# The Pool engine's loop of indirect gathers for the edge aggregation, with a filler instruction between gathers

A Trainium2 kernel in raw Bass, reviewed for correctness before it was run.

## The reference

~~~python
import numpy as np
import jax
import jax.numpy as jnp
def _softmax(x, axis=-1):
    return jax.nn.softmax(x, axis=axis)
def _gelu(x):
    return jax.nn.gelu(x, approximate=True)
def _silu(x):
    return jax.nn.silu(x)
def _sigmoid(x):
    return jax.nn.sigmoid(x)
def _layernorm(x, axis=-1, eps=1e-05):
    m = jnp.mean(x, axis=axis, keepdims=True)
    v = jnp.var(x, axis=axis, keepdims=True)
    return (x - m) / jnp.sqrt(v + eps)
def _scatter_add(tgt, idx, src, axis=0):
    return tgt.at[idx].add(src)
def _segment_sum(src, seg, n):
    return jax.ops.segment_sum(src, seg, n)
kernel_name = 'mk_gnn_ffn_d1_gnn_r8_b80fad'
def setup_inputs(seed: int=0):
    np.random.seed(seed)
    _w = jnp.asarray
    def _rec_inputs():
        import jax
        import jax.numpy as jnp
        _gk = jax.random.key(seed)
        x = -0.0003713 + 1 * jax.random.normal(jax.random.fold_in(_gk, 1), (6250, 256), jnp.float32)
        src = jax.random.randint(jax.random.fold_in(_gk, 2), (100000,), 0, 6250, jnp.int32)
        dst = jnp.minimum((6250 * jax.random.uniform(jax.random.fold_in(_gk, 3), (100000,)) ** 2.0).astype(jnp.int32), 49999)
        _o = jnp.argsort(dst, stable=True)
        src = src[_o]
        dst = dst[_o]
        return (x, src, dst)
    x, src, dst = _rec_inputs()
    def _L0_gnn_setup():
        import jax, jax.numpy as jnp
        import numpy as np
        N_NODES = 6250
        N_EDGES = 200000
        IN_FEATS = 256
        HIDDEN = 512
        OUT_FEATS = 256
        EPS = 0.0
        key = jax.random.key(seed)
        ks = jax.random.split(key, 6)
        x = jax.random.normal(ks[0], (N_NODES, IN_FEATS), dtype=jnp.float32)
        edge_row = jax.random.randint(ks[1], (N_EDGES,), 0, N_NODES, dtype=jnp.int32)
        edge_col = jax.random.randint(ks[2], (N_EDGES,), 0, N_NODES, dtype=jnp.int32)
        W1 = jax.random.uniform(ks[3], (IN_FEATS, HIDDEN), dtype=jnp.float32, minval=-1.0 / np.sqrt(IN_FEATS), maxval=1.0 / np.sqrt(IN_FEATS))
        b1 = jnp.zeros((HIDDEN,), dtype=jnp.float32)
        W2 = jax.random.uniform(ks[4], (HIDDEN, OUT_FEATS), dtype=jnp.float32, minval=-1.0 / np.sqrt(HIDDEN), maxval=1.0 / np.sqrt(HIDDEN))
        b2 = jnp.zeros((OUT_FEATS,), dtype=jnp.float32)
        return {'x': x, 'edge_row': edge_row, 'edge_col': edge_col, 'W1': W1, 'b1': b1, 'W2': W2, 'b2': b2}
    _L0_gnn_all = _L0_gnn_setup()
    _L0_gnn_in = {k: v for k, v in _L0_gnn_all.items() if k in ('W1', 'b1', 'W2', 'b2')}
    del _L0_gnn_all
    def _L0_ffn_setup():
        import jax, jax.numpy as jnp
        import numpy as np
        BN_EPS = 0.001
        def _bn(h, g, b, m, v):
            return g * (h - m) * jax.lax.rsqrt(v + BN_EPS) + b
        key = jax.random.key(seed)
        ks = jax.random.split(key, 8)
        B, F, Df = (256, 64, 256)
        E, H, D = (8, 256, 256)
        s1 = 1.0 / np.sqrt(Df)
        s2 = 1.0 / np.sqrt(H)
        return {'x': jax.random.normal(ks[0], (B, F, Df), jnp.float32), 'Wr': jax.random.normal(ks[1], (Df, E), jnp.float32) * s1, 'br': jnp.zeros((E,), jnp.float32), 'W1': jax.random.normal(ks[2], (E, Df, H), jnp.float32) * s1, 'b1': jnp.zeros((E, H), jnp.float32), 'g1': jnp.ones((E, H), jnp.float32), 'be1': jnp.zeros((E, H), jnp.float32), 'm1': jnp.zeros((E, H), jnp.float32), 'v1': jnp.ones((E, H), jnp.float32), 'W2': jax.random.normal(ks[3], (E, H, H), jnp.float32) * s2, 'b2': jnp.zeros((E, H), jnp.float32), 'g2': jnp.ones((E, H), jnp.float32), 'be2': jnp.zeros((E, H), jnp.float32), 'm2': jnp.zeros((E, H), jnp.float32), 'v2': jnp.ones((E, H), jnp.float32), 'Wo': jax.random.normal(ks[4], (E, H, D), jnp.float32) * s2, 'bo': jnp.zeros((E, D), jnp.float32)}
    _L0_ffn_all = _L0_ffn_setup()
    _L0_ffn_in = {k: v for k, v in _L0_ffn_all.items() if k in ('Wr', 'br', 'W1', 'b1', 'g1', 'be1', 'm1', 'v1', 'W2', 'b2', 'g2', 'be2', 'm2', 'v2', 'Wo', 'bo')}
    del _L0_ffn_all
    return {'x': x, 'src': src, 'dst': dst, 'L0_gnn_W1': _L0_gnn_in['W1'], 'L0_gnn_b1': _L0_gnn_in['b1'], 'L0_gnn_W2': _L0_gnn_in['W2'], 'L0_gnn_b2': _L0_gnn_in['b2'], 'L0_ffn_Wr': _L0_ffn_in['Wr'], 'L0_ffn_br': _L0_ffn_in['br'], 'L0_ffn_W1': _L0_ffn_in['W1'], 'L0_ffn_b1': _L0_ffn_in['b1'], 'L0_ffn_g1': _L0_ffn_in['g1'], 'L0_ffn_be1': _L0_ffn_in['be1'], 'L0_ffn_m1': _L0_ffn_in['m1'], 'L0_ffn_v1': _L0_ffn_in['v1'], 'L0_ffn_W2': _L0_ffn_in['W2'], 'L0_ffn_b2': _L0_ffn_in['b2'], 'L0_ffn_g2': _L0_ffn_in['g2'], 'L0_ffn_be2': _L0_ffn_in['be2'], 'L0_ffn_m2': _L0_ffn_in['m2'], 'L0_ffn_v2': _L0_ffn_in['v2'], 'L0_ffn_Wo': _L0_ffn_in['Wo'], 'L0_ffn_bo': _L0_ffn_in['bo']}
def reference(x, src, dst, L0_gnn_W1, L0_gnn_b1, L0_gnn_W2, L0_gnn_b2, L0_ffn_Wr, L0_ffn_br, L0_ffn_W1, L0_ffn_b1, L0_ffn_g1, L0_ffn_be1, L0_ffn_m1, L0_ffn_v1, L0_ffn_W2, L0_ffn_b2, L0_ffn_g2, L0_ffn_be2, L0_ffn_m2, L0_ffn_v2, L0_ffn_Wo, L0_ffn_bo):
    import jax
    import jax.numpy as jnp
    def _L0_gnn_ref(x, edge_row, edge_col, W1, b1, W2, b2):
        import jax, jax.numpy as jnp
        import numpy as np
        N_NODES = 6250
        N_EDGES = 200000
        IN_FEATS = 256
        HIDDEN = 512
        OUT_FEATS = 256
        EPS = 0.0
        agg = jax.ops.segment_sum(x[edge_col], edge_row, num_segments=N_NODES)
        h = agg + (1.0 + EPS) * x
        h = h @ W1 + b1
        out = h @ W2 + b2
        return out
    def _L0_ffn_ref(x, Wr, br, W1, b1, g1, be1, m1, v1, W2, b2, g2, be2, m2, v2, Wo, bo):
        import jax, jax.numpy as jnp
        import numpy as np
        BN_EPS = 0.001
        def _bn(h, g, b, m, v):
            return g * (h - m) * jax.lax.rsqrt(v + BN_EPS) + b
        feat = jnp.mean(x, axis=0)
        w = jax.nn.softmax(feat @ Wr + br, axis=-1)
        h = jnp.einsum('bfd,edh->bfeh', x, W1) + b1
        h = jax.nn.relu(_bn(h, g1, be1, m1, v1))
        h = jnp.einsum('bfeh,ehk->bfek', h, W2) + b2
        h = jax.nn.relu(_bn(h, g2, be2, m2, v2))
        y = jnp.einsum('bfeh,ehd->bfed', h, Wo) + bo
        return jnp.einsum('bfed,fe->bfd', y, w)
    x = x + _L0_gnn_ref(_layernorm(x, axis=-1), src, dst, L0_gnn_W1, L0_gnn_b1, L0_gnn_W2, L0_gnn_b2)
    x = x + _L0_ffn_ref(_layernorm(x, axis=-1)[None], L0_ffn_Wr, L0_ffn_br, L0_ffn_W1, L0_ffn_b1, L0_ffn_g1, L0_ffn_be1, L0_ffn_m1, L0_ffn_v1, L0_ffn_W2, L0_ffn_b2, L0_ffn_g2, L0_ffn_be2, L0_ffn_m2, L0_ffn_v2, L0_ffn_Wo, L0_ffn_bo)[0]
    return x
_drawn_inputs = setup_inputs
def setup_inputs(seed=0):
    import zlib
    import numpy as np
    out = dict(_drawn_inputs(seed))
    spreads = {'L0_gnn_b1': (0.0, 0.1),
     'L0_gnn_b2': (0.0, 0.1),
     'L0_ffn_br': (0.0, 0.398),
     'L0_ffn_b1': (0.0, 0.536),
     'L0_ffn_g1': (1.0, 0.2),
     'L0_ffn_be1': (0.0, 0.544),
     'L0_ffn_m1': (0.0, 0.526),
     'L0_ffn_v1': (1.0, 0.6),
     'L0_ffn_b2': (0.0, 0.381),
     'L0_ffn_g2': (1.0, 0.2),
     'L0_ffn_be2': (0.0, 0.4),
     'L0_ffn_m2': (0.0, 0.391),
     'L0_ffn_v2': (1.0, 0.6),
     'L0_ffn_bo': (0.0, 0.284)}
    factors = {}
    for name, (base, spread) in spreads.items():
        noise = np.random.default_rng([zlib.crc32(name.encode()), seed]).standard_normal(out[name].shape)
        drawn = base * np.exp(spread * noise) if base else spread * noise
        out[name] = jnp.asarray(drawn.astype(out[name].dtype))
    for name, factor in factors.items():
        out[name] = (out[name] * factor).astype(out[name].dtype)
    return out
~~~

## The kernel before

This version passed the check below.

Parts that the change does not touch are left out, as marked.

~~~python
import itertools
from contextlib import ExitStack
import concourse.bass as bass
from concourse import mybir
F32 = mybir.dt.float32
F16 = mybir.dt.float16
I32 = mybir.dt.int32
ALU = mybir.AluOpType
ACT = mybir.ActivationFunctionType
AX = mybir.AxisListType
ENG = mybir.EngineType
P = 128
N = 6250
D = 256
KD = D // P
HID = 512
KH = HID // P
E_EDGES = 100000
EX = 8
BINS = -(-N // P)
LAST = N - (BINS - 1) * P
NPAD = BINS * P
EP, EF = 125, 800
EDGE_ROWS = [(0, 112), (112, 13)]
SW = 1024
NBLK = SW // P
TILES = -(-E_EDGES // P)
BOUND = TILES + BINS - 1
GT = 4
GS = [1, 2, 3, 3] + [GT] * 7 + [3] * 4
G = len(GS)
FIRST = [sum(GS[:g]) for g in range(G + 1)]
NENT = BOUND
NPAIR = NENT // 2
HE = NENT // 2
EPC = 10
CHUNKS = NENT // EPC
RW = 12
assert FIRST[G] == BINS and NENT % 2 == 0 and NENT == EPC * CHUNKS
SLOTS = 18
RING = SLOTS // 2
TK_SLOT = (SLOTS * D - NENT) // D
RE = (NENT - SLOTS) // 2
# ... lines 44 to 89 left out
BITS = 13
MASK = (1 << BITS) - 1
KEYBASE = 0x20000000
PADKEY = KEYBASE | (MASK << BITS) | MASK
EPS_LN = 1e-5
EPS_BN = 1e-3
WS = 64.0
BN_NAMES = ["b1", "g1", "be1", "m1", "v1", "b2", "g2", "be2", "m2", "v2"]
def build(nc, x, src, dst, gW1, gb1, gW2, gb2, Wr, br, bn, W1, W2, Wo, bo, out):
    xn_dram = nc.dram_tensor("xn_hilo", (NPAD, 2 * D), F16, kind="Internal").ap()
    x_dram = nc.dram_tensor("x_whole_bins", (NPAD, D), F32, kind="Internal").ap()
    with ExitStack() as ctx:
        def sb(name, shape, dt):
            return ctx.enter_context(nc.sbuf_tensor(name, shape, dt))
        def ps(name, shape, dt=F32):
            return ctx.enter_context(nc.psum_tensor(name, shape, dt))
        def sem(name):
            return ctx.enter_context(nc.semaphore(name))
# ... lines 108 to 114 left out
        khalf = sb("khalf", [P, SW // 2], F32)
        idle = sb("idle", [P, 2], F32)
        srel = sb("srel", [P, NENT], F32)
        bofs = sb("bofs", [1, CHUNKS, RW], I32)
# ... lines 119 to 217 left out
        PA = ps("PA", [P, 2, 512])
        PB = ps("PB", [P, 2, 512])
        PT = ps("PT", [P, 2, 512])
        PN = ps("PN", [P, 2, D])
        PL = ps("PL", [P, 2, D])
        SHARED = (PN, PL, PT[:, 1, :].rearrange("p (a d) -> p a d", a=2))
        PQ = PT[:, 0, :]
# ... lines 225 to 231 left out
            "oh_ready", "select", "own", "nmr_ready", "max_ready", "bo_split", "ent_done", "acc_done",
            "xt_in0", "xt_in1", "xb_ready", "x2_ready", "sd_ready", "y_ready",
            "yT_done", "yhi_ready", "ylo_ready", "lg_done", "ex_ready", "w_ready", "wT_done", "wT_sb",
            "bo_done", "bo_added", "l1_done", "l2_done", "l3_done", "z1_ready", "z2_ready", "lo1_ready", "lo2_ready",
            "y3_added", "out0", "out1", "ord_ready", "mem0")}
        wst_in = [sem(f"wst_in{i}") for i in range(16)]
        gat = [sem(f"gathered{i}") for i in range(SLOTS)]
        plan = entry_plan()
        users = bank_users(plan)
        place_of = {u: i for i, u in enumerate(users)}
        third = {}
        for st in range(EX * G):
            for h in range(halves_of(st)):
                third[st, h] = len(third) + 1
        def loads_upto(g):
            return 16 * sum(GS[i] for i in range(g % 2, g + 1, 2))
        def all_thirds(x):
            return third[x, halves_of(x) - 1]
        def product(n):
            return PT[:, n % 2, :].rearrange("p (a d) -> p a d", a=2)
        def xT(n):
            if n < 3 * EX:
                return wsp32[n // EX][:, n % EX * 512:n % EX * 512 + 512].rearrange("p (k r) -> p k r", k=KD)
            return yt32[:, 1536:1536 + KD * P].rearrange("p (k r) -> p k r", k=KD)
        wst3 = zz[:].rearrange("p a b n -> p (a b n)").rearrange("p (s k n) -> p s k n", s=4, k=KD)
        wst2 = hs[:].rearrange("p a d -> p (a d)").rearrange("p (s k n) -> p s k n", s=2, k=KD)
        def place(n):
            if n >= W_FIRST:
                return 12 + (n - W_FIRST) % 4
            if n < 4:
                return n
            if n < 6:
                return 13 - n
            return (n - 6) % 8
        def stage(n):
            i = place(n)
            return (wst, wst1, wst2, wst3)[i // 4][:, i % 4, :, :]
        def uses(n):
            return sum(place(i) == place(n) for i in range(n + 1))
        def ahead(n):
            return max([i for i in range(n) if place(i) == place(n)], default=None)
        def turned(n):
            bank_ = PT[:, n % 2, :] if n < XHALF else PL[:].rearrange("p a d -> p (a d)")
            return bank_.rearrange("p (k r) -> p k r", k=KD)
        def by_pe(n):
            return n < W_SORT or n < W_FIRST and n % 2 == 1
        def place_by_pe(n):
            return sum(by_pe(i) for i in range(n + 1))
        def place_by_dve(n):
            return n + 1 - place_by_pe(n)
        def rest(n):
            i = place_by_pe(n) - 1
            return PA[:, i % 2, :].rearrange("p (a d) -> p a d", a=2)
        def twos(n):
            return range(2 * n, min(2 * n + 2, BINS))
        def bank(user):
            return SHARED[place_of[user] % len(SHARED)]
        turn_at = []
        block = ctx.enter_context(nc.Block())
        NW = 3 * EX + 1
        def piece(n):
            if n == 0:
                return Wr.rearrange("(k p) e -> p k e", p=P), EX, wrs[:, :, 0, :], wrs[:, :, 1, :]
            l, e = USED[n - 1]
            w = (W1, W2, Wo)[l]
            return w[e].rearrange("(k p) n -> p k n", p=P), D, wsp[l][:, e, :, 0, :], wsp[l][:, e, :, 1, :]
        @block.sync
        def _(sp):
            for r, n in EDGE_ROWS:
                sp.dma_start(edges[r:r + n, 0, :], src.rearrange("(p n) -> p n", p=EP)[r:r + n, :]).then_inc(
                    s["edges_in"], 16)
                sp.dma_start(edges[r:r + n, 1, :], dst.rearrange("(p n) -> p n", p=EP)[r:r + n, :]).then_inc(
                    s["edges_in"], 16)
            sp.wait_ge(s["mem0"], 1)
            for c in range(4):
                sp.dma_start(acc[:, 12 * c:12 * c + 12, :], x[12 * c * P:(12 * c + 12) * P, :].rearrange(
                    "(t p) d -> p t d", p=P)).then_inc(s["x_in"], 16)
            sp.dma_start(acc[0:LAST, BINS - 1, :], x[(BINS - 1) * P:N, :]).then_inc(s["x_in"], 16)
            sp.dma_start(gw1, gW1.rearrange("(k p) n -> p k n", p=P)).then_inc(s["gnnw_in"], 16)
            sp.dma_start(gw2, gW2.rearrange("(k p) n -> p k n", p=P)).then_inc(s["gnnw_in"], 16)
            for j, a in enumerate(bn):
                sp.dma_start(prm[:, j, :], a.rearrange("e (k p) -> (e k) p", p=P)).then_inc(s["small_in"], 16)
            for i in range(3):
                sp.dma_start(bosb[i * EX:(i + 1) * EX, :], bo).then_inc(s["small_in"], 16)
            sp.dma_start(br1[:], br.rearrange("(a n) -> a n", a=1)).then_inc(s["small_in"], 16)
            sp.dma_start(b2r[:], gb2.rearrange("(a n) -> a n", a=1)).then_inc(s["small_in"], 16)
            with nc.allow_non_contiguous_dma(reason="512 biases, once"):
                sp.dma_start(b1c[:], gb1.rearrange("(c p) -> p c", p=P)).then_inc(s["small_in"], 16)
            sp.wait_ge(s["x_in"], 16 * 5)
            for c in range(4):
                sp.dma_start(x_dram[12 * c * P:(12 * c + 12) * P, :].rearrange("(t p) d -> p t d", p=P),
                             acc[:, 12 * c:12 * c + 12, :]).then_inc(s["x_stored"], 16)
            sp.dma_start(x_dram[(BINS - 1) * P:NPAD, :], acc[:, BINS - 1, :]).then_inc(s["x_stored"], 16)
            def load_weights(pieces):
                for n in pieces:
                    w, width, _, _ = piece(n)
                    old = ahead(n)
                    if 8 <= place(n) < 12:
                        sp.wait_ge(s["turned"], 4 * 6 + 2)
                    elif place(n) >= 4 and old is None:
                        sp.wait_ge(s["sched_pe"], 6 + NBLK)
                    if old is not None:
                        sp.wait_ge(s["whi_ready"], old + 1)
                        if by_pe(old):
                            sp.wait_ge(s["wlo_ready"], place_by_pe(old))
                        else:
                            sp.wait_ge(s["wlo_dve"], place_by_dve(old))
                    sp.dma_start(stage(n)[:, :, 0:width], w).then_inc(wst_in[place(n)], 16)
            load_weights(range(4))
            for n in range(TWOS):
                w = len(twos(n))
                sp.wait_ge(s["xnhi_ready"], n + 1)
                sp.wait_ge(s["xnlo_ready"], n + 1)
                sp.dma_start(xn_dram[2 * n * P:(2 * n + w) * P, :].rearrange("(t p) d -> p t d", p=P),
                             nsx[:, 2 * (n % 4):2 * (n % 4) + w, :]).then_inc(s[f"nst_stored{n % 4}"], 16)
            load_weights(range(4, W_FIRST))
            sp.wait_ge(s["x_stored"], 16 * 5)
            sp.wait_ge(s["ord_ready"], 1)
            sp.wait_ge(s["prep_pe"], 3)
            for i in range(4):
                sp.wait_ge(s[f"nst_stored{i}"], 16 * ((TWOS - 1 - i) // 4 + 1))
            def load_x(g):
                _, b = nc.values_load_multi_w_load_instructions(
                    ordi[0:1, FIRST[g]:FIRST[g + 1]], engines=[ENG.SP], min_val=0, max_val=BINS - 1,
                    skip_runtime_bounds_check_because=IN_RANGE)
                for i in range(GS[g]):
                    sp.dma_start(xt[:, g % 2, i, :], x_dram[bass.ds(b[i] * P, P), :]).then_inc(s[f"xt_in{g % 2}"], 16)
            def store(g):
                _, b = nc.values_load_multi_w_load_instructions(
                    ordi[0:1, FIRST[g]:FIRST[g + 1]], engines=[ENG.SP], min_val=0, max_val=BINS - 1,
                    skip_runtime_bounds_check_because=IN_RANGE)
                sp.wait_ge(s["y3_added"], all_thirds(EX * g + EX - 1))
                for i in range(GS[g]):
                    sp.dma_start(out[bass.ds(b[i] * P, P), :], xt[:, g % 2, i, :]).then_inc(s[f"out{g % 2}"], 16)
            load_x(0)
            load_x(1)
            load_weights(range(W_FIRST, NW))
            for g in range(G):
                store(g)
                if g + 2 < G:
                    sp.wait_ge(s[f"out{g % 2}"], loads_upto(g))
                    load_x(g + 2)
            for g in (G - 2, G - 1):
                sp.wait_ge(s[f"out{g % 2}"], loads_upto(g))
        @block.gpsimd
        def _(pool):
            c = [0]
            def step(ins):
                c[0] += 1
                ins.then_inc(s["consts"], 1)
            pool.memset(acc[:, BINS - 1, :], 0.0).then_inc(s["mem0"], 1)
            step(pool.memset(ident[:], 0.0))
            step(pool.iota(pidx[:], pattern=[[0, 1]], base=0, channel_multiplier=1))
            step(pool.iota(iri[:], pattern=[[1, P]], base=0, channel_multiplier=0))
            step(pool.iota(pcoli[:], pattern=[[1, NBLK]], base=0, channel_multiplier=NBLK))
            step(pool.memset(ones[:], 1.0))
            step(pool.memset(epsln[:], EPS_LN))
            step(pool.memset(epsbn[:], EPS_BN))
            step(pool.memset(cnt[:], 0.0))
            step(pool.iota(cbi, pattern=[[P, BINS + 1]], base=0, channel_multiplier=0))
            step(pool.iota(iotk.bitcast(I32), pattern=[[1, NENT]], base=0, channel_multiplier=0))
            pool.wait_ge(s["consts"], 10)
            step(pool.affine_select(out=ident[:], in_=ident[:], compare_op=ALU.not_equal, fill=1.0, base=0,
                                    pattern=[[-1, P]], channel_multiplier=1))
            step(pool.tensor_copy(iota_row[:], iri[:]))
            step(pool.tensor_copy(pcol[:], pcoli[:]))
            step(pool.tensor_copy(bcol[:], pidx[:]))
            step(pool.tensor_copy(tk, iotk.bitcast(I32)))
            step(pool.tensor_copy(cbf, cbi))
            pool.wait_ge(s["consts"], 16)
            step(pool.tensor_copy(iotk, tk))
            step(pool.tensor_scalar(nid[:], ident[:], -1.0, None, ALU.mult))
            step(pool.tensor_scalar(wid[:], ident[:], WS, None, ALU.mult))
            step(pool.tensor_scalar(cntb[:], cbf, -1.0, 0.5, ALU.mult, ALU.add))
            step(pool.memset(negd[:], -1.0 / D))
            step(pool.tensor_scalar(cmat[:], ident[:], -1.0 / D, None, ALU.add))
            split = [0]
            def bias(ins):
                split[0] += 1
                ins.then_inc(s["bo_split"], 1)
                pool.wait_ge(s["bo_split"], split[0])
            high, low = nst[0:3 * EX, 2, 0:D], bolow[:]
            pool.wait_ge(s["small_in"], 16 * 16)
            bias(pool.tensor_scalar(lowrow[:, 1:2], bcol[0:3 * EX, :], 2 * EX - 0.5, None, ALU.is_gt))
            bias(pool.tensor_scalar(lowrow[:, 0:1], lowrow[:, 1:2], -1.0, 1.0, ALU.mult, ALU.add))
            bias(pool.tensor_copy(high, bosb[:]))
            bias(pool.tensor_tensor(low, bosb[:], high, ALU.subtract))
            bias(pool.tensor_scalar(low, low, lowrow[:, 1:2], None, ALU.mult))
            bias(pool.tensor_scalar(bosb[:], high, lowrow[:, 0:1], None, ALU.mult))
            bias(pool.tensor_tensor(bo3[:], bosb[:], low, ALU.add))
            for i in range(4):
                pool.wait_ge(s[f"nst_stored{i}"], 16 * ((TWOS - 1 - i) // 4 + 1))
            pool.wait_ge(s["first_ready"], 1)
            for k in range(NENT):
                if k == TK_SLOT or k == SLOTS:
                    pool.wait_ge(s["ord_ready"], 1)
                if k >= SLOTS and k % 2 == 0:
                    pool.wait_ge(s["ent_done"], k // 2 - RING + 1)
                pool.indirect_dma_start(gbuf[:, k % SLOTS, :], None, xn_dram,
                                        bass.IndirectOffsetOnAxis(dsti[:, k:k + 1], 0)).then_inc(gat[k % SLOTS], 16)
        @block.scalar
        def _(act):
            act.wait_ge(s["edges_in"], 32 * len(EDGE_ROWS))
            nc.scalar.activation(srcf[0:EP, :], edges[0:EP, 0, :], ACT.Copy).then_inc(s["srcf_ready"], 1)
            act.wait_ge(s["srcf_ready"], 1)
            act.wait_ge(s["consts"], 20)
            counted = iter(range(BINS + 1))
            def count(n):
                for b in itertools.islice(counted, n):
                    if b:
                        act.wait_ge(s["counted"], b)
                    nc.scalar.activation(junk[0:EP, :], srcf[0:EP, :], ACT.Sign, bias=cntb[0:EP, b:b + 1],
                                         accum_out=cnt[0:EP, b:b + 1]).then_inc(s["counted"], 1)
            def x_transposed(n):
                act.wait_ge(s["xT_done"], n + 1)
                r = len(twos(n)) * P
                nc.scalar.activation(xT(n), turned(n)[:, :, 0:r], ACT.Copy).then_inc(s["xT_sb"], 1)
            def prep(ins):
                ins.then_inc(s["prep_act"], 1)
            def squares(bins):
                for t in bins:
                    if t:
                        act.wait_ge(s["x_squared"], t)
                    nc.scalar.activation(junk2[:, 1, :], acc[:, t, :], ACT.Square, bias=nmean[:, t:t + 1],
                                         accum_out=sqs[:, t:t + 1]).then_inc(s["x_squared"], 1)
            def projected(n):
                act.wait_ge(s["proj_done"], n + 1)
                for i, t in enumerate(twos(n)):
                    nc.scalar.activation(acc[:, t, :], product(n)[:, i, :], ACT.Copy,
                                         scale=xrs[:, t:t + 1]).then_inc(s["acc_set"], 1)
                if n >= 4:
                    act.wait_ge(s[f"nst_stored{n % 4}"], 16 * (n // 4))
                act.wait_ge(s["acc_set"], twos(n)[-1] + 1)
                w = len(twos(n))
                nc.scalar.activation(nsx[:, 2 * (n % 4):2 * (n % 4) + w, 0:D], acc[:, 2 * n:2 * n + w, :],
                                     ACT.Copy).then_inc(s["xnhi_ready"], 1)
            def projected_low(n):
                act.wait_ge(s["xnd_done"], n + 1)
                w = len(twos(n))
                nc.scalar.activation(nsx[:, 2 * (n % 4):2 * (n % 4) + w, D:2 * D], PN[:, 0:w, :],
                                     ACT.Copy).then_inc(s["xnlo_ready"], 1)
            def weight_high(n):
                _, width, hi, _ = piece(n)
                act.wait_ge(wst_in[place(n)], 16 * uses(n))
                nc.scalar.activation(hi, stage(n)[:, :, 0:width], ACT.Copy, scale=WS).then_inc(s["whi_ready"], 1)
            def weight_low(n):
                _, width, _, lo = piece(n)
                act.wait_ge(s["wd_done"], place_by_pe(n))
                nc.scalar.activation(lo, rest(n)[:, :, 0:width], ACT.Copy).then_inc(s["wlo_ready"], 1)
            def summed(n):
                for t in twos(n):
                    if t > 2 * XHALF:
                        act.wait_ge(s["sum_done"], t - 2 * XHALF)
                    nc.scalar.activation(junk2[:, 0, :], acc[:, t, :], ACT.Copy,
                                         accum_out=sums[:, t:t + 1]).then_inc(s["sum_done"], 1)
            count(16)
            for n in range(XHALF):
                x_transposed(n)
                count(1 if n % 3 == 2 else 2)
            act.wait_ge(s["x_summed"], 1)
            nc.scalar.activation(nmean[:, 0:2 * XHALF], PL[:, 0, 0:2 * XHALF], ACT.Copy).then_inc(s["nmean_ready"], 1)
            act.wait_ge(s["small_in"], 16 * 16)
            for c in range(KH):
                prep(nc.scalar.activation(b1b[:, c, :], ones[:], ACT.Copy, scale=b1c[:, c:c + 1]))
            act.wait_ge(s["prep_pe"], 1)
            prep(nc.scalar.activation(w1T.rearrange("p c n -> p (c n)"), PT[:].rearrange("p a n -> p (a n)"), ACT.Copy))
            act.wait_ge(s["nmean_ready"], 1)
            squares(range(16))
            act.wait_ge(s["prep_pe"], 2)
            prep(nc.scalar.activation(W12[:], PN[:], ACT.Copy))
            prep(nc.scalar.activation(brb[:], PL[:, 1, 0:EX], ACT.Copy))
            nc.scalar.activation(b12[:], PL[:, 0, :], ACT.Copy).then_inc(s["b12_ready"], 1)
            squares(range(16, 2 * XHALF))
            act.wait_ge(s["x_squared"], 2 * XHALF)
            nc.scalar.activation(xsd[:, 0:2 * XHALF], sqs[:, 0:2 * XHALF], ACT.Sqrt, bias=epsln[:],
                                 scale=1.0 / D).then_inc(s["xsd_ready"], 1)
            for l in range(2):
                nc.scalar.activation(prw[:, l, 0, :], prm[:, 5 * l + 4, :], ACT.Sqrt,
                                     bias=epsbn[0:2 * EX, :]).then_inc(s["bn_sqrt"], 1)
            count(4)
            for n in range(XHALF, TWOS):
                x_transposed(n)
                summed(n)
                if n == XHALF + 3:
                    act.wait_ge(s["prep_pe"], 3)
                    prep(nc.scalar.activation(W12[:], PN[:], ACT.Copy))
                if n == 19:
                    count(6)
                if n == 20:
                    count(4)
            assert next(counted, None) is None
            act.wait_ge(s["sum_done"], BINS - 2 * XHALF)
            nc.scalar.activation(nmean[:, 2 * XHALF:], sums[:, 2 * XHALF:], ACT.Copy,
                                 scale=-1.0 / D).then_inc(s["nmean_ready"], 1)
            act.wait_ge(s["nmean_ready"], 2)
            act.wait_ge(s["x_stored"], 16 * 5)
            act.wait_ge(s["xrs_ready"], 1)
            rest_squares = iter(range(2 * XHALF, BINS))
            for n in range(TWOS):
                if n == XHALF:
                    act.wait_ge(s["xrs_ready"], 2)
                projected(n)
                if n:
                    projected_low(n - 1)
                if n == 1:
                    act.wait_ge(s["prep_pe"], 4)
                    for l in range(2):
                        prep(nc.scalar.activation(bns[:, l, :], PL[:, 1, 32 * l:32 * l + 16], ACT.Copy))
                        prep(nc.scalar.activation(bnt[:, l, :], PL[:, 1, 32 * l + 16:32 * l + 32], ACT.Copy))
                if n < 9:
                    squares(itertools.islice(rest_squares, 3))
                if n == 8:
                    act.wait_ge(s["x_squared"], BINS)
                    nc.scalar.activation(xsd[:, 2 * XHALF:], sqs[:, 2 * XHALF:], ACT.Sqrt, bias=epsln[:],
                                         scale=1.0 / D).then_inc(s["xsd_ready"], 1)
            projected_low(TWOS - 1)
            assert next(rest_squares, None) is None
            def deviation(g):
                act.wait_ge(s["var_ready"], g + 1)
                nc.scalar.activation(sd[:, 0:GS[g]], mv[:, 0:GS[g], 1], ACT.Sqrt, bias=epsln[:]).then_inc(s["sd_ready"], 1)
            def normalise(g):
                act.wait_ge(s["nmr_ready"], g + 1)
                if g:
                    act.wait_ge(s["yT_done"], halves_upto(g, -1))
                for i in range(GS[g]):
                    nc.scalar.activation(hs[:, i, :], xt[:, g % 2, i, :], ACT.Identity, bias=nmr[:, i:i + 1],
                                         scale=rstd[:, i:i + 1]).then_inc(s["y_ready"], 1)
            weight_high(0)
            for n in range(1, W_SORT):
                weight_high(n)
                weight_low(n - 1)
            weight_low(W_SORT - 1)
            lows = iter([n for n in range(W_SORT, W_FIRST) if by_pe(n)])
            for n in range(W_SORT, W_FIRST):
                weight_high(n)
                if n == W_NEXT:
                    weight_low(next(lows))
                if n >= W_NEXT and n % 2 == 0:
                    weight_low(next(lows))
            for n in lows:
                weight_low(n)
            deviation(0)
            normalise(0)
            def y_high(g, half):
                w = len(bins_of(g, half)) * P
                act.wait_ge(s["yT_done"], halves_upto(g, half))
                nc.scalar.activation(yT[:, g % 2, 0, :, 2 * half * P:2 * half * P + w], PQk[:, :, 0:w],
                                     ACT.Copy).then_inc(s["yhi_ready"], 1)
            def exps(g):
                act.wait_ge(s["max_ready"], g + 1)
                for i in range(GS[g]):
                    nc.scalar.activation(ew[:, i, :], lg[:, i, :], ACT.Exp, bias=nmx[:, i:i + 1],
                                         accum_out=es[:, i:i + 1]).then_inc(s["ex_ready"], 1)
            def weights_T(g):
                act.wait_ge(s["wT_done"], g + 1)
                nc.scalar.activation(wT[:, 0:GS[g] * P], PQ[0:3 * EX, 0:GS[g] * P], ACT.Copy).then_inc(s["wT_sb"], 1)
            def z1(x, h):
                e, w = x % EX, GS[x // EX] * P
                act.wait_ge(s["l1_done"], 2 * x + h + 1)
                if x >= 2:
                    act.wait_ge(s["l2_done"], 2 * x - 2)
                sc, sh = bns[:, 0, 2 * e + h:2 * e + h + 1], bnt[:, 0, 2 * e + h:2 * e + h + 1]
                nc.scalar.activation(h1[:, e % 2, 0, h, 0:w], PA[:, h, 0:w], ACT.Relu, bias=sh, scale=sc)
                nc.scalar.activation(PA[:, h, 0:w], PA[:, h, 0:w], ACT.Relu, bias=sh,
                                     scale=sc).then_inc(s["z1_ready"], 1)
            def z2(x, h):
                e, w = x % EX, GS[x // EX] * P
                act.wait_ge(s["l2_done"], 2 * x + h + 1)
                if x >= 2:
                    act.wait_ge(s["l3_done"], all_thirds(x - 2))
                sc, sh = bns[:, 1, 2 * e + h:2 * e + h + 1], bnt[:, 1, 2 * e + h:2 * e + h + 1]
                nc.scalar.activation(h2[:, e % 2, 0, h, 0:w], PB[:, h, 0:w], ACT.Relu, bias=sh, scale=sc)
                nc.scalar.activation(PB[:, h, 0:w], PB[:, h, 0:w], ACT.Relu, bias=sh,
                                     scale=sc).then_inc(s["z2_ready"], 1)
            for half in range(nhalf(0)):
                y_high(0, half)
            exps(0)
            for h in range(2):
                z1(0, h)
            for x in range(EX * G):
                g, e = divmod(x, EX)
                after = g + 1 < G
                two = after and nhalf(g + 1) == 2
                if after and e == 6:
                    y_high(g + 1, 0)
                if x + 1 < EX * G:
                    z1(x + 1, 0)
                if after and e == 5:
                    deviation(g + 1)
                if x + 1 < EX * G:
                    z1(x + 1, 1)
                if e == 1:
                    weights_T(g)
                z2(x, 0)
                if two and e == 6:
                    y_high(g + 1, 1)
                if after and e == 5:
                    normalise(g + 1)
                z2(x, 1)
                if after and e == 7:
                    exps(g + 1)
# ... lines 633 to 635 left out
        def _(dve):
            V = nc.vector
# ... lines 638 to 920 left out
            def statistics(g, half):
# ... lines 922 to 924 left out
                if half < nhalf(g) - 1:
                    return
                own(V.memset(idle[:, 0:1], 0.0), False)
                for i in range(GS[g]):
                    ins = V.bn_aggr(mv[:, i, :], stat[:, i, :])
                ins.then_inc(s["var_ready"], 1)
            def shift(g):
                T = GS[g]
# ... lines 933 to 942 left out
            def maxima(g):
                T = GS[g]
# ... lines 945 to 950 left out
            def router(g):
                T = GS[g]
# ... lines 953 to 956 left out
            def router_parts(g):
                T = GS[g]
# ... lines 959 to 1086 left out
        def _(pe):
            T_ = nc.tensor
# ... lines 1089 to 1414 left out
IN_RANGE = ("a bin is a sum of at most BINS - 1 ones of the schedule's masks, or the place of the one in a row "
            "of a permutation matrix, whatever the edges are")
PRO_PAIRS = 13
DUE = 5
BIAS_AT = 3
XRS_AT = {2: 8, 4: 2}
W_SORT = 4
W_NEXT = 9
PRO_AT = {"bias": 8, "rows": 8, "shift": 9, "y_T": 10, "y_low": 11}
PLACES = {0: (), 1: (2,), 2: (0, 3), 3: (0, 2, 4), 4: (0, 1, 2, 4), 5: (0, 1, 2, 3, 4)}
SCHED_B = 11
SCHED_M = SCHED_B + 9
SCHED_T = SCHED_M + 5
W_FIRST = 16
W_LATE = {0: range(16, 19), 1: range(19, 21), 2: range(21, 23), 3: range(23, 25)}
USED = sorted(itertools.product(range(3), range(EX)), key=lambda w: (w[1] + w[0] - 1, w[0]))
XHALF = 12
TWOS = (BINS + 1) // 2
# ... lines 1433 to 1441 left out
WARM_GAP = 10
WARM_N = 10
PASSES = [(0, 0), (0, 1), (1, 0)]
LOCAL_CUR = 56 % 2
TILE_LOG = 7
SORTED_IN = (56 + 28 + 70 - TILE_LOG) % 2
def kernel(**inputs):
# ... lines 1449 to 1457 left out
    for name in names:
        a = _np.ascontiguousarray(inputs[name])
        arrays[f"in_{name}"] = a
        aps[name] = nc.dram_tensor(f"in_{name}", a.shape, _mybir.dt.from_np(a.dtype), kind="ExternalInput").ap()
    out = nc.dram_tensor("out_0", (NPAD, D), _mybir.dt.float32, kind="ExternalOutput").ap()
# ... lines 1463 to 1466 left out
~~~

## The change

The Pool queue issues 830 indirect gathers of normalised node rows into an 18-slot ring that later engines drain. Once the ring has been filled, the change puts a one-column `memset` of the scratch tensor `idle` behind every gather, so that gathers are issued at a steadier spacing. Column 1 of `idle` is used because the Vector engine's own filler already writes column 0. No result reads the scratch, so the gathered data and the semaphore protocol are meant to stay as they were.

~~~diff
--- before.py
+++ after.py
@@ -428,8 +428,10 @@
                 if k >= SLOTS and k % 2 == 0:
                     pool.wait_ge(s["ent_done"], k // 2 - RING + 1)
                 pool.indirect_dma_start(gbuf[:, k % SLOTS, :], None, xn_dram,
                                         bass.IndirectOffsetOnAxis(dsti[:, k:k + 1], 0)).then_inc(gat[k % SLOTS], 16)
+                if k >= SLOTS:
+                    pool.memset(idle[:, 1:2], 0.0)
         @block.scalar
         def _(act):
             act.wait_ge(s["edges_in"], 32 * len(EDGE_ROWS))
             nc.scalar.activation(srcf[0:EP, :], edges[0:EP, 0, :], ACT.Copy).then_inc(s["srcf_ready"], 1)
~~~

## The check

The check is the build for the chip, then a run in the instruction-level simulator with its race detector on. The run must end, and the outputs must be finite and agree with the reference within bounds. The ways it can end:

A. it passes
B. a data race: two accesses to the same memory (SBUF, PSUM or DRAM) that nothing orders, a PSUM bank conflict among them
C. a semaphore race: a wait that different increments can meet, or an increment or clear that is not ordered with a wait and can change what the wait sees
D. deadlock or hang: instructions wait on each other for ever, whether the build finds the cycle, the simulator stops, or the run times out
E. NaN or inf turns up in an output or on the way
F. wrong values: finite, but they differ from the reference by more than the check allows
G. a read of memory that was never written or still holds another tile's data, or an access out of bounds
H. the build refuses the kernel: no space, an operand or instruction that the hardware rules do not allow, or a check of the builder such as low-precision accumulation
I. the chip stops the program with an error

## The review, before the run

**Size of the change.** `TILES` is 782 and `BINS` is 49, so `NENT` is 830. With `SLOTS = 18`, the new `pool.memset(idle[:, 1:2], 0.0)` runs for k = 18 to 829, which is 812 times. Each one writes the same four bytes on all 128 partitions.

**Bounds, space and operands.** `idle` is `[P, 2]` F32 and already allocated, so column 1 is in range and 4-byte aligned. It lies in SBUF, which Pool may write. The build has nothing new to refuse.

**Overlap with the Vector engine.** The only other use shown is `own(V.memset(idle[:, 0:1], 0.0), False)`. It writes bytes 0 to 3 of each row and Pool writes bytes 4 to 7, so the two are disjoint. No shown line reads either column, so NaN or a wrong value cannot come from here.

**Gather ring.** Slot reuse still depends on `pool.wait_ge(s["ent_done"], k // 2 - RING + 1)`. At k = 18 this asks for 1, and at k = 828 it asks for 414 - 9 + 1 = 406. The memset increments nothing and clears nothing, so every `gat` and `ent_done` count is unchanged. `TK_SLOT` is 14, and its `ord_ready` wait comes before the first memset.

**Deadlock.** The memset carries no wait. It delays Pool only for its own short duration, and no new wait edge appears. Sharing the SBUF port with the Vector engine can stall it but cannot create a cycle.

**Numerics.** No arithmetic operand changes.

**Memset against memset.** This is the doubtful place. The 812 instructions all write `idle[:, 1:2]`, none has a `then_inc`, and no Pool wait covers an earlier one.
- Take k = 18 and k = 19. After the memset of k = 18 comes the gather of k = 19, with no wait because 19 is odd, and then the second memset of the same bytes.
- At even k the wait is on `ent_done`. That count follows the consumption of older gathers. Their `gat` increments report that a DMA has landed, not that an earlier Pool memset has finished.
- The gather between two memsets does not read or write `idle` and signals only its own slot's semaphore.

So the only order between the writes is Pool program order. The Trainium skill's GPSIMD Engine Reference says consecutive Pool instructions are not a barrier between the cores. Each core does serve its own 16 partitions in order, so the stored zeros would be harmless on silicon. A race detector that wants a completion edge between two writes does not look at the value.

**Evidence on what the detector accepts.** The passing code has same-engine write-after-read with no wait. `z1` reads `PA[:, h, 0:w]` and the next activation overwrites it.

For repeated writes to scratch, the code is stricter. `count` waits on `counted` before each new write of `junk`. `squares` waits on `x_squared` before rewriting `junk2[:, 1, :]`, and `summed` waits on `sum_done` before rewriting `junk2[:, 0, :]`. Their accumulator outputs go to different columns. `exps`, with separate `ew` and `es` slices, uses no such wait.

The pattern suggests that two writes of the same bytes by one engine need a semaphore between them. The new memset has none.

**What could make it pass.** The detector may treat Pool writes as ordered by the queue, or may count the intervening gather as a separator. The Vector filler before `bn_aggr` hints that an intervening instruction may matter there, but the body of `own` is not shown. This is the main uncertainty.

**Least trusted place:** `pool.memset(idle[:, 1:2], 0.0)` against its own previous trip. A semaphore incremented by each memset and waited on before the next would close it.

Chances: A 38%, B 55%, C 1%, D 2%, E 0.5%, F 1%, G 0.5%, H 1.5%, I 0.5%.

Forecast: B.

## The result

The version failed with a data race.

~~~text
RaceCondition: Single-core race (core 0)
WRITE(idle) without proper synchronization with prior op WRITE(idle) which is Pool instruction #55, but this WRITE is only synchronized with Pool instructions through #35.
Prior Instruction I-1276 :  PL Memset out=[dt.float32@idle_set+1:[[2, 128], [1, 1]]] mode=Const constant=0 
Current Instruction I-1280 :  PL Memset out=[dt.float32@idle_set+1:[[2, 128], [1, 1]]] mode=Const constant=0 
~~~

## The repair

A later version passed the same check. Against the failing version:

~~~diff
--- before.py
+++ after.py
@@ -227,19 +227,19 @@
             "edges_in", "x_in", "gnnw_in", "small_in", "consts", "keys", "sorted_step", "turned", "diag",
             "srcf_ready", "counted", "xT_done", "xT_sb", "x_summed", "sum_done", "nmean_ready", "x_squared", "var_ready", "xsd_ready",
             "xrs_ready", "x_stored", "proj_done", "acc_set", "xnhi_ready", "xnd_done", "wd_done", "xnlo_ready", "wlo_dve", "nst_stored0", "nst_stored1",
             "nst_stored2", "nst_stored3", "whi_ready", "wlo_ready",
             "prep_pe", "prep_dve", "prep_act", "firsts", "first_ready", "prep_own", "bn_sqrt", "sched_dve", "sched_pe", "b12_ready",
             "oh_ready", "select", "own", "nmr_ready", "max_ready", "bo_split", "ent_done", "acc_done",
             "xt_in0", "xt_in1", "xb_ready", "x2_ready", "sd_ready", "y_ready",
             "yT_done", "yhi_ready", "ylo_ready", "lg_done", "ex_ready", "w_ready", "wT_done", "wT_sb",
             "bo_done", "bo_added", "l1_done", "l2_done", "l3_done", "z1_ready", "z2_ready", "lo1_ready", "lo2_ready",
-            "y3_added", "out0", "out1", "ord_ready", "mem0")}
+            "y3_added", "paced", "out0", "out1", "ord_ready", "mem0")}
         wst_in = [sem(f"wst_in{i}") for i in range(16)]
         gat = [sem(f"gathered{i}") for i in range(SLOTS)]
         plan = entry_plan()
         users = bank_users(plan)
         place_of = {u: i for i, u in enumerate(users)}
         third = {}
         for st in range(EX * G):
             for h in range(halves_of(st)):
                 third[st, h] = len(third) + 1
@@ -421,22 +421,23 @@
             bias(pool.tensor_tensor(bo3[:], bosb[:], low, ALU.add))
             for i in range(4):
                 pool.wait_ge(s[f"nst_stored{i}"], 16 * ((TWOS - 1 - i) // 4 + 1))
             pool.wait_ge(s["first_ready"], 1)
             for k in range(NENT):
                 if k == TK_SLOT or k == SLOTS:
                     pool.wait_ge(s["ord_ready"], 1)
                 if k >= SLOTS and k % 2 == 0:
                     pool.wait_ge(s["ent_done"], k // 2 - RING + 1)
+                if k > SLOTS:
+                    pool.memset(junk[:, 400:656], 0.0).then_inc(s["paced"], 1)
+                    pool.wait_ge(s["paced"], k - SLOTS)
                 pool.indirect_dma_start(gbuf[:, k % SLOTS, :], None, xn_dram,
                                         bass.IndirectOffsetOnAxis(dsti[:, k:k + 1], 0)).then_inc(gat[k % SLOTS], 16)
-                if k >= SLOTS:
-                    pool.memset(idle[:, 1:2], 0.0)
         @block.scalar
         def _(act):
             act.wait_ge(s["edges_in"], 32 * len(EDGE_ROWS))
             nc.scalar.activation(srcf[0:EP, :], edges[0:EP, 0, :], ACT.Copy).then_inc(s["srcf_ready"], 1)
             act.wait_ge(s["srcf_ready"], 1)
             act.wait_ge(s["consts"], 20)
             counted = iter(range(BINS + 1))
             def count(n):
                 for b in itertools.islice(counted, n):
~~~

## Which parts matter

Each of these was run through the same check:

- only the part of the repair at lines 236 to 236 (from `"y3_added", "out0", "out1", "ord_ready", "mem0")}`) of the failing version: failed with a data race, as before

## Why

**The fault.** The change adds `pool.memset(idle[:, 1:2], 0.0)` behind every gather from k = 18 on. All 812 trips write the same four bytes on each of the 128 partitions. The memset has no `then_inc`, and nothing in the loop waits for its completion. The next trip writes the same bytes with only queue order between the two writes. The tool prints exactly that pair: two Pool memsets, both at `idle_set+1:[[2, 128], [1, 1]]`.

**The numbers in the message.** They fit one way of counting: with gathers included and waits left out.
- The Pool block has 30 instructions before the loop: 1 memset of `acc`, then 10, 6 and 6 constants, then 7 in `bias`. They are #6 to #35.
- Gather k is then #36 + k up to k = 18, which is #54, and the first new memset is #55. Trip 19 takes #56 and #57. Trip 18 is gather #54 and memset #55.
- So the prior write is the memset of trip 18, and the current one is that of trip 19.
- Before its gather, trip 18 waits for `ent_done` at `k // 2 - RING + 1` = 9 - 9 + 1 = 1, and trip 19 has no such wait. That means one pair of gathers, k = 0 and 1, has been consumed. #35 is the last `bias` instruction, whose completion Pool waits for on `bo_split`.

"Only synchronized with Pool instructions through #35" therefore reads as the reach of the last `bo_split` wait. The ring's wait vouches for old gathers, not for an earlier Pool memset. It can never cover the memset of the trip before. This reading is inferred from the count; the tool does not name loop trips.

**The repair.** Two loop lines carry it: the memset gains `.then_inc(s["paced"], 1)`, and `pool.wait_ge(s["paced"], k - SLOTS)` follows it. The first such trip is k = 19 and waits for 1; the last is k = 829 and waits for 811. One increment per trip meets one wait per trip, and only Pool increments `paced`. When trip k + 1 issues its memset, Pool has already waited for the completion of trip k's. This is a true completion edge, so it cures the missing order rather than hiding it.

Adding `"paced"` to the semaphore list is needed for the name to exist. Run alone, it failed with a data race as before, so the loop edit is what decides.

**What has nothing to do with the race, by reading:**
- the move of the memset in front of the gather;
- the wider target of 256 columns;
- the switch from `idle` to `junk[:, 400:656]`;
- the start at `k > SLOTS` in place of `k >= SLOTS`, except that the wait's count goes with it: with the old start it would have to be `k - SLOTS + 1`.

Without the wait, the `junk` memsets would still overwrite each other unordered (not run). Keeping `idle[:, 1:2]` and adding only the increment and the wait, with the start at `k > SLOTS` that the wait's count `k - SLOTS` needs, should also pass (not run).

**Not settled.** The first `junk` memset comes after ScalarE's `count` by a path in the printed code: ScalarE raises `xnhi_ready` after all of `count`, SP waits for it before its stores of `xn_dram`, and Pool waits for those stores on `nst_stored0` to `nst_stored3` before the loop. For the last `count` write, whose own increment no shown line waits for, that path rests on ScalarE's queue order. Other uses of `junk` may stand in the left-out lines; the later version's pass shows only that the check found enough order.

## On a chip

Most likely only the checker objects: every write stores the same zero, and no shown line reads `idle[:, 1:2]`. The Trainium skill's GPSIMD Engine Reference says each core serves its own 16 partitions of every instruction and moves to the next one after its own share, so no core writes another's bytes here. The left-out lines could in principle read that column, and no chip run is shown.

## The review in hindsight

The forecast was right, and the deciding step was the look at the new write against its own previous trip: "The 812 instructions all write `idle[:, 1:2]`, none has a `then_inc`, and no Pool wait covers an earlier one." The review also saw why the ring's wait does not help, saying that `ent_done` "follows the consumption of older gathers".

It left 38% on a pass because "The detector may treat Pool writes as ordered by the queue". The repeated scratch writes it compared with came from ScalarE: `count`, `squares`, `summed`, and `exps` as a counterexample. Closer evidence stood in the same Pool block. `bias` follows each instruction with `pool.wait_ge(s["bo_split"], split[0])`, including the rewrite of `low` in place, and `pool.wait_ge(s["consts"], 10)` stands before `affine_select` rewrites `ident`. Those places also read what was written before, so they do not prove the write-after-write case, but they show Pool code that does not rely on its own program order at those places.

The example pair, k = 18 and k = 19, is unordered by the same argument, and the count fits it as the pair reported.

## What to carry to other kernels

When a filler or pacing instruction goes into a loop, check its output against its own previous trip, even if nobody reads it. In the run above, two writes of the same bytes by one engine with no completion wait between them were reported as a race. A wait inside the loop helps only if its count covers the trip just before; a ring's reuse wait covers older work. An increment on the filler and a wait for it before the next one gives that edge.
